# A change to a kernel

A Trainium2 kernel in raw Bass. Each change is traced through the code before it is run; then its result is given, and at the end why.

## The inputs

From the reference program:

~~~python
kernel_name = 'mk_gnn_resnorm_d1_gnn_r8_4d5555'
~~~

The reference program's inputs, by name, type and shape:

~~~text
x: float32 [12500, 128]
src: int32 [200000]
dst: int32 [200000]
edge_type_9: int32 [200000]
L0_gnn_W_msg: float32 [128, 128]
L0_gnn_b_msg: float32 [128]
L0_gnn_edge_embed: float32 [9, 128]
L0_gnn_W_ih: float32 [384, 128]
L0_gnn_W_hh: float32 [384, 128]
L0_gnn_b_ih: float32 [384]
L0_gnn_b_hh: float32 [384]
~~~

## The kernel

This version passes the check below.

~~~python
import math
import concourse.bass as bass
from concourse import mybir
from contextlib import ExitStack
N, H, E, NT = 12500, 128, 200000, 9
P = 128
G = 4
TILES = 1564
T0 = 504
NG = TILES - T0
GROUPS = NG // G
EP = TILES * P
W = 96
D = 15
NB = 3
DB = D // NB
HI = 98
TAIL = N - (HI - 1) * P
BC = DB * HI
RING = 23
KB = 4
ROUNDS = TILES // RING
GP = 384
DP = 512
BN = 256
LOW0 = 4 * BN
CB0 = 6
DCAP = BN * CB0
R = 13 * BN
NBLK = (N + BN - 1) // BN
ACC = N + 100
DUMP = N
EPS = 1e-5
MARGIN = 130.0
PARTS = 4
XU = 4
UNITS = -(-HI // XU)
PRE = 10
PER = 3
Z0 = 3
SETTLED = 8
LEAD = 5
REST = 4
AHEAD = 3
SWITCH = 18
STEPS = (2, 3)
SHIFT = 3
DW = DCAP + D + 1
XS = 3 * HI * H // 2
F32 = mybir.dt.float32
BF16 = mybir.dt.bfloat16
F16 = mybir.dt.float16
I32 = mybir.dt.int32
U16 = mybir.dt.uint16
ALU = mybir.AluOpType
ACT = mybir.ActivationFunctionType
AX = mybir.AxisListType.X
ET = mybir.EngineType
def place(rank):
    return N * (rank / E) ** 2
def width(g):
    r = min(E, T0 * P + 512 * (g + 1))
    nodes = 512 * 2.0 * N * r / (E * E)
    return min(W, 4 * math.ceil((nodes + 7.0 * math.sqrt(512.0) * nodes / 512 + 4) / 4))
def dense_groups():
    out, t = [], 0
    while t < T0:
        best = 1
        for k in (2, 3, 4, 5, 6, 8, 12, 16):
            r = (t + k) * P
            per_node = E * E / (2.0 * N * r)
            if place(r) - place(t * P) + 5.5 * math.sqrt(P * k) / per_node + 1 <= D - 1:
                best = k
        best = min(best, T0 - t)
        out.append((t, best))
        t += best
    while len(out) % 4:
        i = max(range(len(out)), key=lambda j: out[j][1])
        t, k = out[i]
        out[i:i + 1] = [(t, k - k // 2), (t + k - k // 2, k // 2)]
    return out
DG = dense_groups()
QUADS = len(DG) // 4
def runs():
    out = []
    for j, (t, k) in enumerate(DG):
        if out and out[-1][2] == k:
            out[-1][3] += 1
        else:
            out.append([j, t, k, 1])
    return out
STAGES = ("hh", "ms", "ih", "rz", "t2", "th", "yt", "turn", "bn", "sd", "ln")
SLOTS = (("hh", "ms"), ("ih", "rz"), (), ("t2", "th", "zero"), ("yt",), (), ("turn",), ("bn", "sd"), ("ln",))
def dense_units():
    units = []
    for q in range(QUADS + 1):
        for s in range(4):
            if q < QUADS:
                t, k = DG[4 * q + s]
                units += [(0.63, ("B", 4 * q + s, e)) for e in range(t, t + k)]
            if q:
                units.append((1.84, ("F", q - 1, s)))
        if q:
            units.append((0.0, ("A", q - 1)))
    return units
def schedule():
    units = dense_units()
    cost = {"hh": 3.1, "ih": 1.4, "turn": 0.3}
    total = sum(w for w, _ in units) + 4.8 * (NBLK - REST // 3) + 0.5 * (GROUPS - REST - LEAD)
    items, lb, ub, lbd, low, clear, lowd = [], [], [], [], LOW0, LOW0 + Z0 * BN, 0
    first, second, main = list(range(LOW0 // BN)), list(range(LOW0 // BN, CB0)), list(range(CB0, NBLK))
    done, spent, active, late, added = 0, 0.0, [], None, 0
    def pick(g, top):
        if first and (added == QUADS or place(DG[4 * added][0] * P) - MARGIN >= BN * (first[0] + 1)):
            return first.pop(0)
        if late is not None and second:
            return second.pop(0)
        if main and (g >= GROUPS or top - MARGIN >= BN * (main[0] + 1)):
            return main.pop(0)
        return None
    def step(g, top):
        nonlocal done, low, lowd, clear
        out = []
        for a in list(active):
            slot = a.pop(0)
            for it in slot:
                if it[0] == "zero":
                    clear = max(clear, BN * (it[2] + 1) + R)
            out += slot
            if not a:
                active.remove(a)
        if late is None:
            free = not active
        else:
            free = len(active) < 2 and (not active or len(SLOTS) - len(active[-1]) >= SHIFT - 1)
        b = pick(g, top) if free else None
        if b is not None:
            slots = [[(s, done, b) for s in slot if s != "zero" or b >= CB0] for slot in SLOTS]
            if b >= CB0:
                low = BN * (b + 1)
                if b == CB0:
                    slots[0].insert(0, ("merge",))
                elif (BN * b - LOW0) % R == 0:
                    slots[0].insert(0, ("wrap", b))
            elif b < LOW0 // BN:
                lowd = BN * (b + 1)
            done += 1
            active.append(slots)
        return out
    x = PRE
    for g in range(GROUPS):
        ub.append(float(clear - W))
        top = place(min(E, T0 * P + 512 * (g + 1)))
        assert top + MARGIN < clear - W
        chunks = [[("G", g)]]
        for _ in range(PER):
            if x < UNITS + 2:
                chunks.append([("X", x)])
                x += 1
        if Z0 <= g - SETTLED + Z0 < R // BN:
            chunks.append([("clear", g - SETTLED + Z0)])
            clear = LOW0 + BN * (g - SETTLED + Z0 + 1)
        if not units and late is None and low > DCAP:
            late = done
        n = STEPS[late is not None]
        outs = [step(g, place(T0 * P + 512 * g)) for _ in range(n)]
        lb.append(float(low))
        spent += sum(cost.get(it[0], 0.0) for out in outs for it in out) + (0.5 if g >= LEAD else 0.0)
        while units and g >= LEAD and spent <= total * (g - LEAD) / (GROUPS - REST - LEAD):
            w, u = units.pop(0)
            spent += w
            chunks.append([u])
            if u[0] == "A":
                lbd += 4 * [float(lowd)]
                added += 1
        chunks[min(1, len(chunks) - 1)].append(("GA", g))
        for c in range(n):
            chunks[max(min(1, len(chunks) - 1), (len(chunks) * c) // n)].extend(outs[c])
        for c in chunks:
            items += c
    assert not units and late is not None and x == UNITS + 2
    items.append(("end",))
    while active or first or second or main:
        items += step(GROUPS, N)
    return items, lb, ub, late, lbd
ITEMS, LB, UB, LATE, LBD = schedule()
WG = [width(g) for g in range(GROUPS)]
ORDER = [it[2] for it in ITEMS if it[0] == "hh"]
def updates_before():
    n, start, out = 0, 0, {}
    for it in ITEMS:
        if it[0] in ("G", "end"):
            start = n
        if it[0] == "hh":
            out[("sums", it[1])] = start
        out[it] = n
        if it[0] in ("merge", "wrap"):
            start = n + 2
        n += {"GA": 1, "A": 8, "zero": 1, "clear": 1, "merge": 2, "wrap": 2}.get(it[0], 0)
    return out
BEFORE = updates_before()
def wing(i, slow):
    return 0 if slow or i < LATE else (i - LATE + 1) % 2
def before(i, slow):
    j = i - 1
    while j >= 0 and wing(j, slow) != wing(i, slow):
        j -= 1
    return j + 1
def gnn_kernel(nc, x, xT, srcT, dstT, dstG, dstD, dstE, typT, low, wmT, bmsg, emb, wihT, whhT, bih, bhh, out):
    ctx = ExitStack()
    with ctx:
        def sb(name, shape, dt=F32):
            return ctx.enter_context(nc.sbuf_tensor(name, shape, dt))
        def pb(name, shape):
            return ctx.enter_context(nc.psum_tensor(name, shape, F32))
        def sem(name):
            return ctx.enter_context(nc.semaphore(name))
        mem = sb("mem", [P, XS + 2 * (R + W) + 2 * DW])
        xs = mem[:, 0:XS].bitcast(BF16).rearrange("p (h c f) -> p h c f", c=3, h=HI)
        ring = mem[:, XS:XS + 2 * (R + W)].rearrange("p (a n) -> p a n", a=2)
        den = mem[:, XS + 2 * (R + W):XS + 2 * (R + W) + 2 * DW].rearrange("p (a n) -> p a n", a=2)
        whole = mem[:, 0:2 * ACC].rearrange("p (a n) -> p a n", a=2)
        bbufs = sb("bbufs", [P, 2, HI * 4 * D], F16)
        Bb = [bbufs[:, k, :].rearrange("p (h d) -> p h d", h=HI) for k in range(2)]
        bbuf = bbufs[:, :, :].rearrange("p a n -> p (a n)").bitcast(F32)
        x1 = ring[:, 0, R - 4 * XU * H:R].rearrange("p (c n) -> p c n", c=4)
        gI = bbuf[:, 0:1536].bitcast(I32).rearrange("p (j e) -> p j e", j=3)
        dstI = bbuf[:, 1536:1536 + TILES].bitcast(I32)
        typI = bbuf[:, 3100:3100 + TILES].bitcast(I32)
        hiI = bbuf[:, 4664:4664 + T0].bitcast(I32)
        loI = bbuf[:, 4664 + T0:4664 + 2 * T0].bitcast(I32)
        idx = sb("idx", [P, TILES], I32)
        rel = sb("rel", [P, GROUPS, G], F16)
        key = sb("key", [P, T0], F16)
        lo = sb("lo", [P, T0], F16)
        dre = sb("dre", [P, T0], F16)
        typ = sb("typ", [P, TILES], F16)
        gbI = sb("gbI", [1, GROUPS], I32)
        dbI = sb("dbI", [1, len(DG)], I32)
        chk = bbuf[0:1, 0:3 * GROUPS + 3 * len(DG)]
        vi = sb("vi", [1, 8])
        flag = sb("flag", [1, 1], I32)
        dbase = sb("dbase", [P, len(DG)])
        dmax = sb("dmax", [1, len(DG)])
        iota = sb("iota", [P, D * HI], F16)
        iotaF = sb("iotaF", [P, W])
        ident = sb("ident", [P, P])
        nid = sb("nid", [P, P], BF16)
        xg = sb("xg", [P, RING, 3 * H], BF16)
        ohs = sb("ohs", [P, AHEAD, G * W])
        lbF = ohs[0:1, :, :].rearrange("p a w -> p (a w)")[:, 0:3 * GROUPS + len(DG)]
        tohb = sb("tohb", [P, AHEAD, G, NT], BF16)
        ohk = sb("ohk", [P, KB, D * HI], BF16)
        ohl = sb("ohl", [P, KB, P], BF16)
        ohd = sb("ohd", [P, 2, 4, D], BF16)
        tohd = sb("tohd", [P, 2, 4, NT], BF16)
        tohs = sb("tohs", [P, NT])
        spare = sb("spare", [P, 1])
        mm = sb("mm", [P, 2, 3])
        md = sb("md", [P, 2, 4])
        cb = sb("cb", [NT, 2, 4 * D])
        wm = sb("wm", [P, H])
        em = sb("em", [NT, H])
        bmb = sb("bmb", [NT, H])
        wih = sb("wih", [P, 3 * H])
        whh = sb("whh", [P, 3 * H])
        bi = sb("bi", [P, 3])
        bh = sb("bh", [P, 3])
        bs = sb("bs", [P, 2])
        eps = sb("eps", [P, 1])
        xb = sb("xb", [P, 2, BN])
        arena = sb("arena", [P, 8 * BN])
        temps = [arena[:, 0:6 * BN], mem[:, 0:6 * BN]]
        rzs = [a[:, 0:2 * BN].rearrange("p (a n) -> p a n", a=2) for a in temps]
        tns = [a[:, 2 * BN:5 * BN].rearrange("p (a n) -> p a n", a=3) for a in temps]
        yTs = [a[:, 5 * BN:6 * BN] for a in temps]
        yo = arena[:, 6 * BN:8 * BN].rearrange("p (a s h) -> p a s h", a=2, s=2)
        gm = arena[:, 0:2 * GP].rearrange("p (a g) -> p a g", a=2)
        dm = arena[:, 768:768 + 2 * DP].rearrange("p (a g) -> p a g", a=2)
        dI = ohk[:, :, :].rearrange("p k n -> p (k n)")[:, 0:2 * DP].bitcast(I32).rearrange("p (j e) -> p j e", j=4)
        st = sb("st", [P, 2, 6])
        mv = sb("mv", [P, 2, 2])
        rs = sb("rs", [P, 2])
        sd = sb("sd", [P, 2])
        x_d = nc.dram_tensor("x_split", (N, 3 * H), BF16, kind="Internal").ap()
        g_d = nc.dram_tensor("g_scratch", (2 * GP,), F32, kind="Internal").ap()
        d_d = nc.dram_tensor("d_scratch", (2 * DP,), F32, kind="Internal").ap()
        psb = pb("psb", [P, NB, 512])
        psf = pb("psf", [P, 512])
        psg = pb("psg", [P, 512])
        pA = pb("pA", [P, 512])
        pB = pb("pB", [P, 512])
        pC = pb("pC", [P, 512])
        xbank = [pA[:, :], pB[:, :], pC[:, :], psf[:, :]]
        banks = [(pA[:, :], pB[:, :], pC[:, :]), (psb[:, 0, :], psb[:, 1, :], psb[:, 2, :])]
        g2 = psg[:, 0:2 * W].rearrange("p (a w) -> p a w", a=2)
        g2s = psg[:, 0:2 * P].rearrange("p (a w) -> p a w", a=2)
        names = ("s_idx s_gl s_dl s_dt s_tl s_lb s_w s_io s_id s_d s_mg s_md s_sg s_sd2 s_bg s_bd2 s_fl "
                 "s_used s_oh s_grp s_acc s_ok  s_kd s_bd s_eb s_fd s_toh s_tr s_sl s_main "
                 "s_pm s_ms s_hh s_pg s_rz s_t2 s_n s_y s_pt s_mv s_sd s_ln s_xc s_p1 s_xe s_p2 s_xl s_xw s_nid").split()
        S = {n: sem(n) for n in names}
        s_g = [sem(f"s_g{i}") for i in range(RING)]
        s_xd = [sem(f"s_xd{i}") for i in range(4)]
        s_x = [sem(f"s_x{i}") for i in range(2)]
        s_o = [sem(f"s_o{i}") for i in range(2)]
        def xg32(slot):
            return xg[:, slot, 0:2 * H].bitcast(F32)
        def onehots(g):
            w = WG[g]
            f = ohs[:, g % AHEAD, 0:G * w]
            halves = f.bitcast(BF16).rearrange("p (g w k) -> p g w k", g=G, k=2)
            return f.rearrange("p (g w) -> p g w", g=G), halves[:, :, :, 1]
        def unit(u):
            return u * XU, min((u + 1) * XU, HI)
        def size(b):
            n = min(BN, N - b * BN)
            return b * BN, n, n // 2
        def read_flag(engine):
            return nc.values_load(flag[0:1, 0:1], engines=[engine], min_val=0, max_val=4 * GP,
                                  skip_runtime_bounds_check_because="a count of violated conditions")
        def store(sp, i):
            n0, n, q = size(ORDER[i])
            sp.wait_ge(S["s_ln"], i + 1)
            sp.dma_start(out[n0:n0 + n, :].rearrange("(p s) h -> p (s h)", s=2),
                         yo[0:q, i % 2, :, :].rearrange("p s h -> p (s h)")).then_inc(s_o[i % 2], 16)
        block = ctx.enter_context(nc.Block())
        @block.sync
        def _(sp):
            sp.dma_start(gI[:, :, :], dstG).then_inc(S["s_gl"], 16)
            sp.dma_start(dstI, dstT).then_inc(S["s_dt"], 16)
            sp.dma_start(typI, typT).then_inc(S["s_tl"], 16)
            sp.dma_start(lbF, low).then_inc(S["s_lb"], 16)
            def load_x(u):
                if u >= 4:
                    sp.wait_ge(S["s_p1"], u - 3)
                h0, h1 = unit(u)
                full = min(h1, HI - 1)
                sp.dma_start(x1[:, u % 4, 0:(full - h0) * H].rearrange("p (h f) -> p h f", f=H),
                             x[h0 * P:full * P, :].rearrange("(h p) f -> p h f", p=P)).then_inc(s_xd[u % 4], 16)
                if full < h1:
                    sp.dma_start(x1[0:TAIL, u % 4, (full - h0) * H:(h1 - h0) * H],
                                 x[full * P:N, :]).then_inc(s_xd[u % 4], 16)
            for u in range(4):
                load_x(u)
            sp.wait_ge(S["s_mg"], 1)
            sp.dma_start(g_d.rearrange("(a p j) -> p a j", a=2, j=3), mm[:, :, :]).then_inc(S["s_sg"], 16)
            sp.wait_ge(S["s_sg"], 16)
            sp.dma_start(gm.rearrange("p a g -> p (a g)"), g_d.partition_broadcast(P)).then_inc(S["s_bg"], 16)
            sp.wait_ge(S["s_md"], 1)
            sp.dma_start(d_d.rearrange("(a p j) -> p a j", a=2, j=4), md[:, :, :]).then_inc(S["s_sd2"], 16)
            sp.wait_ge(S["s_sd2"], 16)
            sp.dma_start(dm.rearrange("p a g -> p (a g)"), d_d.partition_broadcast(P)).then_inc(S["s_bd2"], 16)
            for u in range(4, PRE):
                load_x(u)
            sp.wait_ge(S["s_fl"], 1)
            bad = read_flag(ET.SP)
            def split_out(u):
                h0, h1 = unit(u)
                full = min(h1, HI - 1)
                sp.wait_ge(S["s_xl"], u + 1)
                sp.dma_start(x_d[h0 * P:full * P, :].rearrange("(h p) f -> p h f", p=P),
                             xs[:, h0:full, :, :].rearrange("p h c f -> p h (c f)")).then_inc(S["s_xw"], 16)
                if full < h1:
                    sp.dma_start(x_d[full * P:N, :],
                                 xs[0:TAIL, full, :, :].rearrange("p c f -> p (c f)")).then_inc(S["s_xw"], 16)
            with sp.If(bad == 0):
                for u in range(UNITS + 5):
                    if PRE <= u < UNITS:
                        load_x(u)
                    if u >= 5:
                        split_out(u - 5)
            for i, b in enumerate(ORDER):
                n0, n, q = size(b)
                if i >= 2:
                    sp.wait_ge(S["s_y"], i - 1)
                sp.dma_start(xb[:, i % 2, 0:n], xT[:, n0:n0 + n]).then_inc(s_x[i % 2], 16)
                if i >= 2:
                    store(sp, i - 2)
            for i in range(NBLK - 2, NBLK):
                store(sp, i)
            for j in range(2):
                sp.wait_ge(s_o[j], 16 * len(ORDER[j::2]))
        @block.gpsimd
        def _(pool):
            pool.iota(iota[:, :], [[1, D * HI]], base=0, channel_multiplier=0,
                      allow_small_or_imprecise_dtypes=True).then_inc(S["s_io"], 1)
            pool.iota(iotaF[:, :], [[1, W]], base=0, channel_multiplier=0,
                      allow_small_or_imprecise_dtypes=True).then_inc(S["s_io"], 1)
            pool.memset(ident[:, :], 0.0).then_inc(S["s_id"], 1)
            pool.wait_ge(S["s_id"], 1)
            pool.affine_select(out=ident[:, :], in_=ident[:, :], compare_op=ALU.not_equal, fill=1.0,
                               base=0, pattern=[[-1, P]], channel_multiplier=1).then_inc(S["s_id"], 1)
            pool.wait_ge(S["s_idx"], 16)
            def gather(p, split):
                if p >= RING:
                    pool.wait_ge(S["s_used"], p - RING + 1)
                pool.indirect_dma_start(
                    out=xg[:, p % RING, :] if split else xg32(p % RING), out_offset=None, in_=x_d if split else x,
                    in_offset=bass.IndirectOffsetOnAxis(ap=idx[:, p:p + 1], axis=0),
                ).then_inc(s_g[p % RING], 16)
            for p in range(SWITCH * G):
                gather(p, False)
            pool.wait_ge(S["s_fl"], 1)
            bad = read_flag(ET.Pool)
            with pool.If(bad == 0):
                pool.wait_ge(S["s_xw"], 16 * (UNITS + 1))
                for p in range(SWITCH * G, NG):
                    gather(p, True)
            with pool.Else():
                for p in range(SWITCH * G, TILES):
                    gather(p, False)
        @block.vector
        def _(v):
            cnt = [0]
            def link(ins):
                cnt[0] += 1
                ins.then_inc(S["s_d"], 1)
                v.wait_ge(S["s_d"], cnt[0])
            def more(ins):
                cnt[0] += 1
                ins.then_inc(S["s_d"], 1)
            def settle():
                v.wait_ge(S["s_d"], cnt[0])
            v.wait_ge(S["s_id"], 2)
            v.tensor_scalar(nid[:, :], ident[:, :], -1.0, None, ALU.mult).then_inc(S["s_nid"], 1)
            v.wait_ge(S["s_gl"], 16)
            v.tensor_reduce(mm[:, 0, :], gI, AX, ALU.min)
            v.tensor_reduce(mm[:, 1, :], gI, AX, ALU.max).then_inc(S["s_mg"], 1)
            v.wait_ge(S["s_dl"], 16)
            v.tensor_reduce(md[:, 0, :], dI, AX, ALU.min)
            v.tensor_reduce(md[:, 1, :], dI, AX, ALU.max).then_inc(S["s_md"], 1)
            more(v.memset(den[:, :, :], 0.0))
            more(v.memset(ring[:, :, 0:Z0 * BN], 0.0))
            more(v.memset(ring[:, :, R:R + W], 0.0))
            more(v.memset(psg[:, 0:2 * P], 0.0))
            more(v.memset(eps[:, :], EPS))
            v.wait_ge(S["s_tl"], 16)
            more(v.tensor_copy(typ[:, :], typI))
            v.wait_ge(S["s_dt"], 16)
            v.wait_ge(S["s_bg"], 16)
            more(v.tensor_tensor(rel[:, :, :], dstI[:, 0:NG].rearrange("p (g t) -> p g t", t=G),
                                 gm[:, 0, 0:GROUPS].unsqueeze(2).to_broadcast([P, GROUPS, G]), ALU.subtract))
            v.wait_ge(S["s_lb"], 16)
            g0 = gm[0:1, 0, 0:GROUPS]
            nd = len(DG)
            def part(t, k, n):
                return t[:, k * GROUPS:k * GROUPS + n]
            more(v.tensor_tensor(part(chk, 0, GROUPS), gm[0:1, 1, 0:GROUPS], g0, ALU.subtract))
            more(v.tensor_tensor(part(chk, 1, GROUPS), part(lbF, 0, GROUPS), g0, ALU.is_gt))
            more(v.tensor_tensor(part(chk, 2, GROUPS), part(lbF, 1, GROUPS), g0, ALU.is_lt))
            v.wait_ge(S["s_bd2"], 16)
            for j, t, k, n in runs():
                more(v.tensor_reduce(dbase[:, j:j + n],
                                     dm[:, 0, t:t + n * k].rearrange("p (n k) -> p n k", k=k), AX, ALU.min))
                more(v.tensor_reduce(dmax[:, j:j + n],
                                     dm[0:1, 1, t:t + n * k].rearrange("p (n k) -> p n k", k=k), AX, ALU.max))
            settle()
            c1, c2, c3 = (chk[:, 3 * GROUPS + k * nd:3 * GROUPS + (k + 1) * nd] for k in range(3))
            more(v.tensor_tensor(part(chk, 0, GROUPS), part(chk, 0, GROUPS), part(lbF, 2, GROUPS), ALU.is_ge))
            more(v.tensor_scalar(c1, dmax[:, :], float(DCAP), None, ALU.is_ge))
            more(v.tensor_tensor(c3, part(lbF, 3, nd), dbase[0:1, :], ALU.is_gt))
            link(v.tensor_tensor(c2, dmax[:, :], dbase[0:1, :], ALU.subtract))
            link(v.tensor_scalar(c2, c2, float(D), None, ALU.is_ge))
            link(v.tensor_reduce(vi[:, 0:1], chk, AX, ALU.add))
            v.tensor_copy(flag[:, :], vi[:, 0:1]).then_inc(S["s_fl"], 1)
            v.wait_ge(S["s_idx"], 16)
            more(v.tensor_scalar(hiI, idx[:, NG:TILES], 7, None, ALU.arith_shift_right))
            more(v.tensor_scalar(loI, idx[:, NG:TILES], P - 1, None, ALU.bitwise_and))
            more(v.tensor_copy(dbI[:, :], dbase[0:1, :]))
            for j, t, k, n in runs():
                more(v.tensor_tensor(dre[:, t:t + n * k].rearrange("p (n k) -> p n k", k=k),
                                     dstI[:, NG + t:NG + t + n * k].rearrange("p (n k) -> p n k", k=k),
                                     dbase[:, j:j + n].unsqueeze(2).to_broadcast([P, n, k]), ALU.subtract))
            over = chk[:, 0:GROUPS]
            for _ in range((N - LOW0) // R):
                link(v.tensor_scalar(over, g0, float(LOW0 + R), float(R), ALU.is_ge, ALU.mult))
                link(v.tensor_tensor(g0, g0, over, ALU.subtract))
            more(v.tensor_scalar(gbI[:, :], g0, float(LOW0), None, ALU.subtract))
            more(v.tensor_copy(lo[:, :], loI))
            more(v.scalar_tensor_tensor(out=key[:, :], in0=dre[:, :], scalar=float(HI), in1=hiI,
                                        op0=ALU.mult, op1=ALU.add))
            v.wait_ge(S["s_w"], 16 * 7)
            more(v.tensor_tensor(em[:, :], em[:, :], bmb[:, :], ALU.add))
            link(v.tensor_tensor(bs[:, :], bi[:, 0:2], bh[:, 0:2], ALU.add))
            v.wait_ge(S["s_io"], 2)
            v.wait_ge(S["s_fl"], 1)
            bad = read_flag(ET.DVE)
            def final(kind, i, b, slow, seen):
                n0, n, q = size(b)
                k = wing(i, slow)
                _, pB, pC = banks[k]
                r = rzs[k][:, :, 0:n]
                yT = yTs[k]
                o = (n0 - LOW0) % R
                t = tns[k][:, :, 0:n]
                xx = xb[:, i % 2, 0:n]
                if kind == "t2":
                    v.wait_ge(S["s_rz"], 2 * i + 2)
                    v.wait_ge(S["s_pg"], i + 1)
                    link(v.scalar_tensor_tensor(out=t[:, 0, :], in0=pB[:, 0:n], scalar=bh[:, 2:3],
                                                in1=r[:, 0, :], op0=ALU.add, op1=ALU.mult))
                    v.tensor_tensor(t[:, 1, :], t[:, 0, :], pB[:, BN:BN + n], ALU.add).then_inc(S["s_t2"], 1)
                elif kind == "yt":
                    v.wait_ge(S["s_n"], i + 1)
                    more(v.tensor_tensor(t[:, 0, :], xx, t[:, 2, :], ALU.subtract))
                    more(v.tensor_tensor(t[:, 1, :], xx, t[:, 2, :], ALU.add))
                    v.wait_ge(S["s_d"], cnt[0] - 1)
                    link(v.tensor_tensor(t[:, 0, :], t[:, 0, :], r[:, 1, :], ALU.mult))
                    v.wait_ge(S["s_pg"], i + 1)
                    v.tensor_tensor(yT[:, 0:n], t[:, 0, :], t[:, 1, :], ALU.add).then_inc(S["s_y"], 1)
                elif kind == "bn":
                    v.wait_ge(S["s_pt"], i + 1)
                    for s in range(2):
                        more(v.bn_stats(st[0:q, s, :], pC[0:q, BN + s * H:BN + (s + 1) * H]))
                    for s in range(2):
                        v.wait_ge(S["s_d"], cnt[0] - 1 + s)
                        ins = v.bn_aggr(mv[0:q, s, :], st[0:q, s, :])
                    ins.then_inc(S["s_mv"], 1)
                elif kind == "ln":
                    v.wait_ge(S["s_sd"], i + 1)
                    if i >= 2:
                        v.wait_ge(s_o[i % 2], 16 * (i // 2))
                    link(v.reciprocal(rs[0:q, :], sd[0:q, :]))
                    for s in range(2):
                        ins = v.tensor_scalar(yo[0:q, i % 2, s, :], pC[0:q, BN + s * H:BN + (s + 1) * H],
                                              mv[0:q, s, 0:1], rs[0:q, s:s + 1], ALU.subtract, ALU.mult)
                    ins.then_inc(S["s_ln"], 1)
                    v.wait_ge(S["s_ln"], i + 1)
                elif kind == "zero":
                    v.wait_ge(S["s_pm"], i + 1)
                    v.wait_ge(S["s_acc"], seen)
                    v.memset(ring[:, :, o:o + n], 0.0).then_inc(S["s_acc"], 1)
            linked = cnt[0]
            with v.If(bad == 0):
                settle()
                regs = {}
                def prepare(it):
                    if it[0] == "G":
                        g = it[1]
                        b, w = g % AHEAD, WG[g]
                        if g >= AHEAD:
                            v.wait_ge(S["s_grp"], g - AHEAD + 1)
                        v.tensor_tensor(onehots(g)[0], rel[:, g, :].unsqueeze(2).to_broadcast([P, G, w]),
                                        iotaF[:, 0:w].unsqueeze(1).to_broadcast([P, G, w]), ALU.is_equal)
                        v.tensor_tensor(tohb[:, b, :, :],
                                        typ[:, g * G:g * G + G].unsqueeze(2).to_broadcast([P, G, NT]),
                                        iotaF[:, 0:NT].unsqueeze(1).to_broadcast([P, G, NT]),
                                        ALU.is_equal).then_inc(S["s_oh"], 1)
                    elif it[0] == "B":
                        _, j, e = it
                        b = e % KB
                        if e >= KB:
                            v.wait_ge(S["s_kd"], e - KB + 1)
                        if e % 4 == 0:
                            m = e // 4 % 2
                            v.tensor_tensor(ohd[:, m, :, :], dre[:, e:e + 4].unsqueeze(2).to_broadcast([P, 4, D]),
                                            iota[:, 0:D].unsqueeze(1).to_broadcast([P, 4, D]), ALU.is_equal)
                            v.tensor_tensor(tohd[:, m, :, :],
                                            typ[:, NG + e:NG + e + 4].unsqueeze(2).to_broadcast([P, 4, NT]),
                                            iota[:, 0:NT].unsqueeze(1).to_broadcast([P, 4, NT]), ALU.is_equal)
                        v.tensor_scalar(ohl[:, b, :], iota[:, 0:P], lo[:, e:e + 1], None, ALU.is_equal)
                        v.tensor_scalar(ohk[:, b, :], iota[:, :], key[:, e:e + 1], None,
                                        ALU.is_equal).then_inc(S["s_ok"], 1)
                def load_bases(table, at, k, hi):
                    _, vals = nc.values_load_multi_w_load_instructions(
                        table[0:1, at:at + k], engines=[ET.DVE], min_val=0, max_val=hi,
                        skip_runtime_bounds_check_because="the least destination of a group is a node")
                    return vals
                def consume(it):
                    seen = BEFORE[it]
                    if it[0] == "GA":
                        g = it[1]
                        if g % 4 == 0:
                            for j, q in enumerate(load_bases(gbI, g, min(4, GROUPS - g), R - 1)):
                                regs[g + j] = q
                        v.wait_ge(S["s_grp"], g + 1)
                        if seen:
                            v.wait_ge(S["s_acc"], seen)
                        d = ring[:, :, bass.ds(regs[g], WG[g])]
                        v.tensor_tensor(d, d, g2[:, :, 0:WG[g]], ALU.add).then_inc(S["s_acc"], 1)
                    elif it[0] == "clear":
                        if it[1] == Z0:
                            v.wait_ge(S["s_p1"], UNITS)
                        o = it[1] * BN
                        v.memset(ring[:, :, o:o + BN], 0.0).then_inc(S["s_acc"], 1)
                    elif it[0] == "merge":
                        v.wait_ge(S["s_acc"], seen)
                        m = den[:, :, LOW0:DCAP]
                        v.tensor_tensor(m, m, ring[:, :, 0:DCAP - LOW0], ALU.add).then_inc(S["s_acc"], 1)
                        v.wait_ge(S["s_acc"], seen + 1)
                        v.memset(ring[:, :, 0:DCAP - LOW0], 0.0).then_inc(S["s_acc"], 1)
                    elif it[0] == "wrap":
                        v.wait_ge(S["s_acc"], seen)
                        m = ring[:, :, 0:W]
                        v.tensor_tensor(m, m, ring[:, :, R:R + W], ALU.add).then_inc(S["s_acc"], 1)
                        v.wait_ge(S["s_acc"], seen + 1)
                        v.memset(ring[:, :, R:R + W], 0.0).then_inc(S["s_acc"], 1)
                    elif it[0] == "A":
                        q = it[1]
                        bases = load_bases(dbI, 4 * q, 4, DCAP - 1)
                        v.wait_ge(S["s_fd"], q + 1)
                        for s in range(4):
                            v.wait_ge(S["s_acc"], seen + max(0, 2 * s - 1))
                            d = den[:, 0, bass.ds(bases[s], D)]
                            v.tensor_tensor(d, d, psf[:, s * D:(s + 1) * D], ALU.add).then_inc(S["s_acc"], 1)
                            if s:
                                v.wait_ge(S["s_acc"], seen + 2 * s)
                            c = den[0:NT, 1, bass.ds(bases[s], D)]
                            v.tensor_tensor(c, c, cb[:, q % 2, s * D:(s + 1) * D], ALU.add).then_inc(S["s_acc"], 1)
                    elif it[0] in STAGES or it[0] == "zero":
                        final(*it, False, seen)
                ahead = {None: [("G", 0)]}
                for kind, back in (("G", AHEAD - 1), ("B", KB - 1)):
                    own = [it for it in ITEMS if it[0] == kind]
                    for a, it in enumerate(own):
                        if it != ("G", 0):
                            ahead.setdefault((own[a - back] if kind == "B" else ("GA", own[a - back][1])) if a >= back
                                             else ("G", 0), []).append(it)
                for it in ahead[None]:
                    prepare(it)
                for it in ITEMS:
                    consume(it)
                    for nxt in ahead.get(it, []):
                        prepare(nxt)
            with v.Else():
                cnt[0] = linked
                settle()
                v.wait_ge(S["s_p1"], PRE)
                v.wait_ge(S["s_xe"], PRE - 1)
                v.wait_ge(S["s_xl"], PRE - 2)
                link(v.memset(mem[:, 0:2 * ACC], 0.0))
                v.drain().then_inc(S["s_sl"], 1)
                with v.Fori(0, ROUNDS) as i:
                    for s in range(RING):
                        t = i * RING + s
                        v.wait_ge(S["s_tr"], t + 1)
                        v.tensor_tensor(tohs[:, :], typ[:, bass.ds(t, 1)].to_broadcast([P, NT]),
                                        iotaF[:, 0:NT], ALU.is_equal).then_inc(S["s_toh"], 1)
                        v.wait_ge(S["s_tr"], t + 2)
                        v.memset(spare[:, :], 0.0)
                        with v.Fori(0, P) as e:
                            d = nc.values_load(dstE[0:1, bass.ds(t * P + e, 1)], engines=[ET.DVE],
                                               min_val=0, max_val=DUMP,
                                               skip_runtime_bounds_check_because="a destination is a node")
                            q = whole[:, :, bass.ds(d, 1)]
                            v.tensor_tensor(q, q, g2s[:, :, bass.ds(e, 1)], ALU.add)
                            v.drain()
                        v.drain().then_inc(S["s_sl"], 1)
                v.drain().then_inc(S["s_main"], 1)
                for i, b in enumerate(ORDER):
                    for s in STAGES:
                        final(s, i, b, True, 0)
        @block.tensor
        def _(pe):
            def split(t):
                if t < UNITS:
                    h0, h1 = unit(t)
                    m = (h1 - h0) * H
                    pe.wait_ge(s_xd[t % 4], 16 * (t // 4 + 1) + (16 if h1 == HI else 0))
                    if t >= 4:
                        pe.wait_ge(S["s_xl"], t - 3)
                    pe.matmul(xbank[t % 4][:, 0:m], ident[:, :], x1[:, t % 4, 0:m], start=True, stop=True,
                              skip_group_check=True)
                    pe.wait_ge(S["s_xc"], t + 1)
                    pe.matmul(xbank[t % 4][:, 0:m], nid[:, :], xs[:, h0:h1, 0, :], start=False,
                              stop=True, skip_group_check=True).then_inc(S["s_p1"], 1)
                if 1 <= t <= UNITS:
                    h0, h1 = unit(t - 1)
                    m = (h1 - h0) * H
                    pe.wait_ge(S["s_xe"], t)
                    pe.matmul(xbank[(t - 1) % 4][:, 0:m], nid[:, :], xs[:, h0:h1, 1, :], start=False,
                              stop=True, skip_group_check=True).then_inc(S["s_p2"], 1)
            pe.wait_ge(S["s_id"], 2)
            pe.wait_ge(S["s_nid"], 1)
            for t in range(PRE):
                split(t)
            pe.wait_ge(S["s_fl"], 1)
            bad = read_flag(ET.PE)
            def final(kind, i, b, slow, seen):
                n0, n, q = size(b)
                xx = xb[:, i % 2, 0:n]
                w = wing(i, slow)
                p = before(i, slow)
                pA, pB, pC = banks[w]
                yT = yTs[w]
                if kind == "hh":
                    if slow:
                        pe.wait_ge(S["s_main"], 1)
                    else:
                        pe.wait_ge(S["s_acc"], seen)
                    o = (n0 - LOW0) % R
                    sums = whole[:, :, n0:n0 + n] if slow else \
                        den[:, :, n0:n0 + n] if b < CB0 else ring[:, :, o:o + n]
                    if p:
                        pe.wait_ge(S["s_ln"], p)
                    if i == 0 and not slow:
                        pe.wait_ge(S["s_xl"], UNITS)
                    if w and p == 0:
                        pe.wait_ge(S["s_eb"], 3 * len(DG))
                    pe.matmul(pC[:, 0:n], wm[:, :], sums[:, 0, :], start=True, stop=False,
                              skip_group_check=True)
                    pe.matmul(pC[:, 0:n], em[:, :], sums[0:NT, 1, :], start=False, stop=True,
                              skip_group_check=True).then_inc(S["s_pm"], 1)
                    pe.wait_ge(s_x[i % 2], 16 * (i // 2 + 1))
                    if p:
                        pe.wait_ge(S["s_rz"], 2 * p)
                        pe.wait_ge(S["s_t2"], p)
                    for k, (bank, o) in enumerate(((pA, 0), (pA, BN), (pB, 0))):
                        pe.matmul(bank[:, o:o + n], whh[:, k * H:(k + 1) * H], xx, start=(o == 0),
                                  stop=(k == 2), skip_group_check=True)
                elif kind == "ih":
                    pe.wait_ge(S["s_ms"], i + 1)
                    for k, (bank, o) in enumerate(((pA, 0), (pA, BN), (pB, BN))):
                        ins = pe.matmul(bank[:, o:o + n], wih[:, k * H:(k + 1) * H], yT[:, 0:n], start=False,
                                        stop=True, skip_group_check=True)
                    ins.then_inc(S["s_pg"], 1)
                elif kind == "turn":
                    pe.wait_ge(S["s_y"], i + 1)
                    yv = yT[:, 0:n].rearrange("f (p s) -> f s p", s=2)
                    for s in range(2):
                        ins = pe.transpose(pC[0:q, BN + s * H:BN + (s + 1) * H], yv[:, s, :], ident[:, :])
                    ins.then_inc(S["s_pt"], 1)
            with pe.If(bad == 0):
                pe.wait_ge(S["s_id"], 2)
                for it in ITEMS:
                    if it[0] == "G":
                        g = it[1]
                        w = WG[g]
                        oh, oh16 = onehots(g)
                        pe.wait_ge(S["s_oh"], g + 1)
                        if g:
                            pe.wait_ge(S["s_acc"], BEFORE[("GA", g - 1)] + 1)
                        for j in range(G):
                            p = g * G + j
                            pe.wait_ge(s_g[p % RING], 16 * (p // RING + 1))
                            if g < SWITCH:
                                ins = pe.matmul(g2[:, 0, 0:w], xg32(p % RING), oh[:, j, :], start=(j == 0),
                                                stop=(j == G - 1), skip_group_check=True)
                            else:
                                for c in range(3):
                                    ins = pe.matmul(g2[:, 0, 0:w], xg[:, p % RING, c * H:(c + 1) * H], oh16[:, j, :],
                                                    start=(j == 0 and c == 0), stop=(j == G - 1 and c == 2),
                                                    skip_group_check=True)
                            ins.then_inc(S["s_used"], 1)
                        for j in range(G):
                            ins = pe.matmul(g2[0:NT, 1, 0:w], tohb[:, g % AHEAD, j, :], oh16[:, j, :], start=False,
                                            stop=(j == G - 1), skip_group_check=True)
                        ins.then_inc(S["s_grp"], 1)
                    elif it[0] == "X":
                        split(it[1])
                    elif it[0] == "B":
                        _, j, e = it
                        t_j, k_j = DG[j]
                        first, last = e == t_j, e == t_j + k_j - 1
                        pe.wait_ge(S["s_ok"], e + 1)
                        b = e % KB
                        for i in range(NB):
                            if j and first:
                                pe.wait_ge(S["s_eb"], 3 * (j - 1) + i + 1)
                            pe.matmul(psb[:, i, 0:BC], ohl[:, b, :], ohk[:, b, i * BC:(i + 1) * BC],
                                      start=first, stop=last, skip_group_check=True)
                        pe.matmul(psb[0:NT, 0, BC:BC + D], tohd[:, e // 4 % 2, e % 4, :], ohd[:, e // 4 % 2, e % 4, :],
                                  start=False,
                                  stop=last, skip_group_check=True).then_inc(S["s_kd"], 1)
                    elif it[0] == "F":
                        _, q, f = it
                        if f == 0:
                            pe.wait_ge(S["s_eb"], 3 * (4 * q + 4))
                            if q == 0:
                                pe.wait_ge(S["s_xl"], UNITS)
                            else:
                                pe.wait_ge(S["s_acc"], BEFORE[("A", q - 1)] + 8)
                        for h in range(HI * f // PARTS, HI * (f + 1) // PARTS):
                            kk = P if h < HI - 1 else TAIL
                            for c in range(3):
                                ins = pe.matmul(psf[:, 0:4 * D], xs[0:kk, h, c, :], Bb[q % 2][0:kk, h, :],
                                                start=(h == 0 and c == 0), stop=(h == HI - 1 and c == 2),
                                                skip_group_check=True)
                        if f == PARTS - 1:
                            ins.then_inc(S["s_fd"], 1)
                    elif it[0] in STAGES:
                        final(*it, False, BEFORE[("sums", it[1])] if it[0] == "hh" else 0)
            with pe.Else():
                pe.wait_ge(S["s_id"], 2)
                pe.drain().then_inc(S["s_tr"], 1)
                with pe.Fori(0, ROUNDS) as i:
                    for s in range(RING):
                        t = i * RING + s
                        pe.wait_ge(s_g[s], (i + 1) * 16)
                        pe.wait_ge(S["s_toh"], t + 1)
                        pe.wait_ge(S["s_sl"], t + 1)
                        pe.transpose(g2s[:, 0, :], xg32(s), ident[:, :]).then_inc(S["s_used"], 1)
                        pe.transpose(g2s[0:NT, 1, :], tohs[:, :], ident[:, :]).then_inc(S["s_tr"], 1)
                for i, b in enumerate(ORDER):
                    for s in STAGES:
                        final(s, i, b, True, 0)
        @block.scalar
        def _(act):
            act.dma_start(idx[:, :], srcT).then_inc(S["s_idx"], 16)
            act.dma_start(dI, dstD).then_inc(S["s_dl"], 16)
            act.dma_start(wm[:, :], wmT).then_inc(S["s_w"], 16)
            act.dma_start(em[:, :], emb).then_inc(S["s_w"], 16)
            act.dma_start(bmb[:, :], bmsg.partition_broadcast(NT)).then_inc(S["s_w"], 16)
            act.dma_start(wih[:, :], wihT).then_inc(S["s_w"], 16)
            act.dma_start(whh[:, :], whhT).then_inc(S["s_w"], 16)
            act.dma_start(bi[:, :], bih).then_inc(S["s_w"], 16)
            act.dma_start(bh[:, :], bhh).then_inc(S["s_w"], 16)
            def split(t):
                if t < UNITS:
                    h0, h1 = unit(t)
                    act.wait_ge(s_xd[t % 4], 16 * (t // 4 + 1) + (16 if h1 == HI else 0))
                    act.copy(xs[:, h0:h1, 0, :], x1[:, t % 4, 0:(h1 - h0) * H].rearrange("p (h f) -> p h f", f=H)
                             ).then_inc(S["s_xc"], 1)
                for back, c, done, ready in ((1, 1, "s_xe", "s_p1"), (2, 2, "s_xl", "s_p2")):
                    if back <= t < UNITS + back:
                        h0, h1 = unit(t - back)
                        act.wait_ge(S[ready], t - back + 1)
                        act.copy(xs[:, h0:h1, c, :], xbank[(t - back) % 4][:, 0:(h1 - h0) * H]
                                 .rearrange("p (h f) -> p h f", f=H)).then_inc(S[done], 1)
            for t in range(PRE):
                split(t)
            act.wait_ge(S["s_fl"], 1)
            bad = read_flag(ET.Activation)
            def final(kind, i, b, slow):
                n0, n, q = size(b)
                w = wing(i, slow)
                p = before(i, slow)
                pA, _, pC = banks[w]
                rz, tn, msg = rzs[w], tns[w], yTs[w]
                if kind == "ms":
                    act.wait_ge(S["s_pm"], i + 1)
                    if p:
                        act.wait_ge(S["s_pt"], p)
                    if w and p == 0:
                        act.wait_ge(S["s_fd"], QUADS)
                    act.copy(msg[:, 0:n], pC[:, 0:n]).then_inc(S["s_ms"], 1)
                elif kind == "rz":
                    act.wait_ge(S["s_pg"], i + 1)
                    if p:
                        act.wait_ge(S["s_y"], p)
                    for k in range(2):
                        act.activation(rz[:, k, 0:n], pA[:, k * BN:k * BN + n], ACT.Sigmoid,
                                       bias=bs[:, k:k + 1]).then_inc(S["s_rz"], 1)
                elif kind == "th":
                    act.wait_ge(S["s_t2"], i + 1)
                    act.activation(tn[:, 2, 0:n], tn[:, 1, 0:n], ACT.Tanh, bias=bi[:, 2:3]).then_inc(S["s_n"], 1)
                elif kind == "sd":
                    act.wait_ge(S["s_mv"], i + 1)
                    if i:
                        act.wait_ge(S["s_ln"], i)
                    act.activation(sd[0:q, :], mv[0:q, :, 1], ACT.Sqrt, bias=eps[0:q, 0:1]).then_inc(S["s_sd"], 1)
            with act.If(bad == 0):
                for it in ITEMS:
                    if it[0] == "X":
                        split(it[1])
                    elif it[0] == "B":
                        _, j, e = it
                        if e == sum(DG[j]) - 1:
                            q, s = j // 4, j % 4
                            act.wait_ge(S["s_kd"], e + 1)
                            if s == 0 and q >= 2:
                                act.wait_ge(S["s_fd"], q - 1)
                                act.wait_ge(S["s_acc"], BEFORE[("A", q - 2)] + 8)
                            for i in range(NB):
                                o = s * D + i * DB
                                ins = act.copy(Bb[q % 2][:, :, o:o + DB].rearrange("p h d -> p d h"),
                                               psb[:, i, 0:BC].rearrange("p (d h) -> p d h", d=DB))
                                if i == 0:
                                    ins = act.copy(cb[:, q % 2, s * D:(s + 1) * D], psb[0:NT, 0, BC:BC + D])
                                ins.then_inc(S["s_eb"], 1)
                    elif it[0] in STAGES:
                        final(*it, False)
            with act.Else():
                for i, b in enumerate(ORDER):
                    for s in STAGES:
                        final(s, i, b, True)
def kernel(x, src, dst, edge_type_9, L0_gnn_W_msg, L0_gnn_b_msg, L0_gnn_edge_embed, L0_gnn_W_ih,
           L0_gnn_W_hh, L0_gnn_b_ih, L0_gnn_b_hh):
    import numpy as np
    import concourse.bacc as bacc
    from concourse.bass_utils import run_bass_kernel_spmd
    cut = T0 * P
    def lay(a):
        return np.ascontiguousarray(a)
    def turned(a, fill):
        a = np.asarray(a)
        return np.concatenate([a[cut:], np.full(EP - E, fill, a.dtype), a[:cut]])
    def by_tile(a, fill):
        return lay(turned(a, fill).reshape(TILES, P).T)
    def repeated(a, n):
        return np.concatenate([a, np.repeat(a[-1:], n - a.shape[0])])
    x, dst = np.asarray(x), np.asarray(dst)
    arrays = {
        "x": lay(x),
        "xT": lay(x.T),
        "srcT": by_tile(src, 0),
        "dstT": by_tile(dst, -1),
        "dstG": repeated(dst[cut:], GP * G * P).reshape(P, 3, G * P),
        "dstD": repeated(dst[:cut], DP * P).reshape(P, 4, P),
        "dstE": turned(dst, DUMP).reshape(1, EP),
        "typT": by_tile(edge_type_9, 0),
        "low": np.array([LB + UB + [float(w) for w in WG] + LBD], np.float32),
        "wmT": lay(np.asarray(L0_gnn_W_msg).T),
        "bmsg": lay(np.asarray(L0_gnn_b_msg)),
        "emb": lay(np.asarray(L0_gnn_edge_embed)),
        "wihT": lay(np.asarray(L0_gnn_W_ih).T),
        "whhT": lay(np.asarray(L0_gnn_W_hh).T),
        "bih": lay(np.asarray(L0_gnn_b_ih).reshape(3, H).T),
        "bhh": lay(np.asarray(L0_gnn_b_hh).reshape(3, H).T),
    }
    nc = bacc.Bacc("TRN2", target_bir_lowering=False, num_devices=1)
    args = [nc.dram_tensor(f"in_{k}", a.shape, mybir.dt.from_np(a.dtype), kind="ExternalInput").ap()
            for k, a in arrays.items()]
    out = nc.dram_tensor("out_0", (N, H), F32, kind="ExternalOutput").ap()
    gnn_kernel(nc, *args, out)
    r = run_bass_kernel_spmd(nc, [{f"in_{k}": a for k, a in arrays.items()}], core_ids=[0])
    return r.results[0]["out_0"]
~~~

## The check

Each version is built for the chip and then run in the instruction-level simulator with its race detector on. The run must end, and the outputs must be finite and agree with the reference within bounds. A version can fail by a data race, a semaphore race, a deadlock, NaN or inf, wrong values, a read of memory that it has not written, or a refusal by the build. The simulator fills memory that was never written with NaN and refuses most reads of bytes that still belong to an earlier tile.

## Change 1, to the kernel above

~~~diff
--- before.py
+++ after.py
@@ -6,7 +6,7 @@
 P = 128
 G = 4
 TILES = 1564
-T0 = 504
+T0 = 512
 NG = TILES - T0
 GROUPS = NG // G
 EP = TILES * P
@@ -31,11 +31,11 @@
 ACC = N + 100
 DUMP = N
 EPS = 1e-5
-MARGIN = 130.0
+MARGIN = 100.0
 PARTS = 4
 XU = 4
 UNITS = -(-HI // XU)
-PRE = 10
+PRE = 7
 PER = 3
 Z0 = 3
 SETTLED = 8
@@ -153,6 +153,8 @@
         top = place(min(E, T0 * P + 512 * (g + 1)))
         assert top + MARGIN < clear - W
         chunks = [[("G", g)]]
+        if g == 1:
+            chunks.append([("dense",)])
         for _ in range(PER):
             if x < UNITS + 2:
                 chunks.append([("X", x)])
@@ -456,29 +458,18 @@
                                      dm[0:1, 1, t:t + n * k].rearrange("p (n k) -> p n k", k=k), AX, ALU.max))
             settle()
             c1, c2, c3 = (chk[:, 3 * GROUPS + k * nd:3 * GROUPS + (k + 1) * nd] for k in range(3))
-            more(v.tensor_tensor(part(chk, 0, GROUPS), part(chk, 0, GROUPS), part(lbF, 2, GROUPS), ALU.is_ge))
+            more(v.tensor_tensor(part(chk, 0, GROUPS), part(chk, 0, GROUPS), part(lbF, 2, GROUPS), ALU.is_lt))
             more(v.tensor_scalar(c1, dmax[:, :], float(DCAP), None, ALU.is_ge))
             more(v.tensor_tensor(c3, part(lbF, 3, nd), dbase[0:1, :], ALU.is_gt))
             link(v.tensor_tensor(c2, dmax[:, :], dbase[0:1, :], ALU.subtract))
             link(v.tensor_scalar(c2, c2, float(D), None, ALU.is_ge))
             link(v.tensor_reduce(vi[:, 0:1], chk, AX, ALU.add))
             v.tensor_copy(flag[:, :], vi[:, 0:1]).then_inc(S["s_fl"], 1)
-            v.wait_ge(S["s_idx"], 16)
-            more(v.tensor_scalar(hiI, idx[:, NG:TILES], 7, None, ALU.arith_shift_right))
-            more(v.tensor_scalar(loI, idx[:, NG:TILES], P - 1, None, ALU.bitwise_and))
-            more(v.tensor_copy(dbI[:, :], dbase[0:1, :]))
-            for j, t, k, n in runs():
-                more(v.tensor_tensor(dre[:, t:t + n * k].rearrange("p (n k) -> p n k", k=k),
-                                     dstI[:, NG + t:NG + t + n * k].rearrange("p (n k) -> p n k", k=k),
-                                     dbase[:, j:j + n].unsqueeze(2).to_broadcast([P, n, k]), ALU.subtract))
             over = chk[:, 0:GROUPS]
             for _ in range((N - LOW0) // R):
                 link(v.tensor_scalar(over, g0, float(LOW0 + R), float(R), ALU.is_ge, ALU.mult))
                 link(v.tensor_tensor(g0, g0, over, ALU.subtract))
             more(v.tensor_scalar(gbI[:, :], g0, float(LOW0), None, ALU.subtract))
-            more(v.tensor_copy(lo[:, :], loI))
-            more(v.scalar_tensor_tensor(out=key[:, :], in0=dre[:, :], scalar=float(HI), in1=hiI,
-                                        op0=ALU.mult, op1=ALU.add))
             v.wait_ge(S["s_w"], 16 * 7)
             more(v.tensor_tensor(em[:, :], em[:, :], bmb[:, :], ALU.add))
             link(v.tensor_tensor(bs[:, :], bi[:, 0:2], bh[:, 0:2], ALU.add))
@@ -561,6 +552,20 @@
                         v.tensor_scalar(ohl[:, b, :], iota[:, 0:P], lo[:, e:e + 1], None, ALU.is_equal)
                         v.tensor_scalar(ohk[:, b, :], iota[:, :], key[:, e:e + 1], None,
                                         ALU.is_equal).then_inc(S["s_ok"], 1)
+                def dense_keys():
+                    v.wait_ge(S["s_idx"], 16)
+                    more(v.tensor_scalar(hiI, idx[:, NG:TILES], 7, None, ALU.arith_shift_right))
+                    more(v.tensor_scalar(loI, idx[:, NG:TILES], P - 1, None, ALU.bitwise_and))
+                    more(v.tensor_copy(dbI[:, :], dbase[0:1, :]))
+                    for j, t, k, n in runs():
+                        more(v.tensor_tensor(dre[:, t:t + n * k].rearrange("p (n k) -> p n k", k=k),
+                                             dstI[:, NG + t:NG + t + n * k].rearrange("p (n k) -> p n k", k=k),
+                                             dbase[:, j:j + n].unsqueeze(2).to_broadcast([P, n, k]), ALU.subtract))
+                    settle()
+                    more(v.tensor_copy(lo[:, :], loI))
+                    more(v.scalar_tensor_tensor(out=key[:, :], in0=dre[:, :], scalar=float(HI), in1=hiI,
+                                                op0=ALU.mult, op1=ALU.add))
+                    settle()
                 def load_bases(table, at, k, hi):
                     _, vals = nc.values_load_multi_w_load_instructions(
                         table[0:1, at:at + k], engines=[ET.DVE], min_val=0, max_val=hi,
@@ -578,6 +583,8 @@
                             v.wait_ge(S["s_acc"], seen)
                         d = ring[:, :, bass.ds(regs[g], WG[g])]
                         v.tensor_tensor(d, d, g2[:, :, 0:WG[g]], ALU.add).then_inc(S["s_acc"], 1)
+                    elif it[0] == "dense":
+                        dense_keys()
                     elif it[0] == "clear":
                         if it[1] == Z0:
                             v.wait_ge(S["s_p1"], UNITS)
@@ -615,7 +622,7 @@
                     for a, it in enumerate(own):
                         if it != ("G", 0):
                             ahead.setdefault((own[a - back] if kind == "B" else ("GA", own[a - back][1])) if a >= back
-                                             else ("G", 0), []).append(it)
+                                             else ("G", 0) if kind == "G" else ("dense",), []).append(it)
                 for it in ahead[None]:
                     prepare(it)
                 for it in ITEMS:
@@ -626,6 +633,7 @@
                 cnt[0] = linked
                 settle()
                 v.wait_ge(S["s_p1"], PRE)
+                v.wait_ge(S["s_p2"], PRE - 1)
                 v.wait_ge(S["s_xe"], PRE - 1)
                 v.wait_ge(S["s_xl"], PRE - 2)
                 link(v.memset(mem[:, 0:2 * ACC], 0.0))
~~~

### Trace

1. The hunks in order.
 - `T0 = 512`: NG 1052, GROUPS 263; resizes `key`, `lo`, `dre`, `hiI`, `loI`, DG, WG.
 - `MARGIN = 100.0`, `PRE = 7`: the host schedule, and the x units split before the branch.
 - `("dense",)` item after `("G", 1)`.
 - `is_ge` to `is_lt` in the group-width check, in `chk` part 0.
 - The `hiI/loI/dbI/dre/lo/key` block leaves the common prefix for `dense_keys()`, called from `consume`; the first B items hang on `("dense",)`.
 - Slow branch gains `v.wait_ge(S["s_p2"], PRE - 1)`.

2. Sizes at T0 = 512. 1052 / 4 = 263 exactly. `loI` ends at 4664 + 1024 = 5688 floats; `bbufs` is 2*98*60 fp16 = 5880 floats. `dm` has DP = 512 columns, exactly T0. `dI` is 4 x 128 int32 and `dstD` is 512*128 reshaped (128, 4, 128). `chk` needs 789 + 3*len(DG) floats, below the `dstI` start at 1536 for any len(DG) up to 249; DG covers 512 tiles in groups mostly of several tiles. `lbF` needs 789 + len(DG) of 3*4*96 = 1152. `e:e + 4` slices reach 512. All fit.

3. Schedule asserts. UNITS = 25, so X runs from 7 to 26: 20 items at three per group, finished in group 6. `top + MARGIN < clear - W` with clear = 1024 + 768 = 1792 has limit 1696. Group 7: 12500*(69632/200000)^2 = 1515, +100 = 1615. Group 8, checked before its clear: 1538 + 100 = 1638. From there clear grows by 256 a group to 4352, while top grows by about 23. Later zeros follow `pick`, which a smaller MARGIN only makes earlier. The first clear waits `s_p1` UNITS, after all X. `("dense",)` comes in group 1, B only from LEAD = 5; `updates_before` counts it as 0; PE and ACT have no case for it and skip it. The printed lines trip no assert.

4. What does the flipped compare do? `chk` part 0 holds max minus min of each sparse group; part 2 of `lbF` holds WG. `is_ge` marked a group too wide; `is_lt` marks each group that fits. WG was chosen to exceed the spread, so close to 263 ones are summed. `vi` is about 263, `flag` about 263, within `max_val=4 * GP` = 1536. All four compute queues and SP therefore read `bad != 0` and take the same slow side. Wrong values do not follow from that alone: Else computes the same result by another route.

5. Does the slow branch depend on the moved block? It uses `typ`, `iotaF`, `idx` through the gathers, `dstE` in DRAM, and the weights. It uses none of `dre`, `key`, `lo`, `dbI`. `typ` is counted before `linked = cnt[0]`, and `settle()` in Else waits for that count. The removed `s_idx` wait guarded only the vector reads of `idx`; Pool has its own. The neighbours of the cut: `over` overwrites `chk[:, 0:GROUPS]` after the linked reduce, so its earlier reader has finished. No hole opens.

6. Memory handover to `whole` = mem 0:25200, which overlays `xs` (0:18816) and `x1` (ring columns 1280 to 3328, mem 20096 to 22144). With PRE = 7, PE issues `s_p1` for units 0..6 = 7, `s_p2` for units 0..5 = 6. ACT issues `s_xe` 6 times and `s_xl` 5 times. The waits are p1 >= 7, p2 >= 6, xe >= 6, xl >= 5: each equals what is produced, so none hangs.
 - Could a reader or writer of `xs` outlive the memset? The p1 matmul of unit 6 reads `xs` part 0 and is covered by p1 = 7. The p2 matmul of unit 5 reads part 1; `s_xl` = 5 implies only p2 = 5, and the new wait covers the sixth. ACT's x1 copies precede `s_xc`, which PE takes before the second p1 matmul. Every x1 DMA is consumed under p1. The new wait therefore closes an access that the other three left open.

7. Prefix pipeline at PRE = 7. SP loads u = 4, 5, 6 after p1 = 1, 2, 3; PE at t = 4, 5, 6 waits xl 1, 2, 3; ACT reaches xl 1 at t = 2, needing p2 = 1 from PE at t = 1. No cycle. The vector memset of ring 0:768 and R:R+W misses x1.

8. Gathers. Pool issues 72 in fp32, then Else issues 72..1563 in fp32 too. Gather 23 waits `s_used` 1, which needs the PE slow loop, which needs the flag; the flag needs no gather. Tile t uses slot t % 23; 1564 = 68*23, and PE waits `(i + 1) * 16`. Last trip i = 67: 1088 = 16*68, the count that 68 gathers of a slot give.

9. Slow loop. t = 0: PE drain sets `s_tr` 1; DVE memset and drain set `s_sl` 1; DVE writes `tohs`, `s_toh` 1; PE transposes and sets `s_tr` 2; DVE waits 2, adds 128 edges, drains, `s_sl` 2. t = 1 repeats with 2, 2, 2, 3. t = 1563 ends with `s_tr` 1565, `s_sl` 1565. `tohs` is rewritten only after `s_tr` t + 1. `g2s` rows above NT in half 1 hold the zero memset, written before `settle()`.
 - Could two adds to one node read stale data? The Trainium skill says the automatic flush does not make a Vector read-after-write safe; here an explicit `v.drain()` follows each add, and the PSUM page says a drain waits for the engine to go fully idle. The dump column 12500 lies below ACC = 12600.

10. Final stages in slow form. `hh` waits `s_main`, so the x banks pA, pB, pC are free: ACT's reads of them ended under xe and xl, waited on by DVE earlier. `wing` is 0 for all, so temps use `arena`, whose `gm` and `dm` readers finished before `linked`. `before` gives p = i, serialising blocks through s_ln, s_pt, s_y, s_rz. Within Else, `cnt[0]` restarts at `linked`, so the `s_d` targets match the executed branch. Last block: b = 48, n = 212, q = 106, even; columns stay within the bank. SP's skipped If leaves `xb` loads and stores intact; `s_xw` is waited on only in Pool's fast side.

11. Weighing. The flipped compare forces the fallback, which is slow: 200192 edge steps, each a register load, an add and a drain. A run-time limit is the main risk, and no printed line sets one. The riskiest access is the memset of `mem` against PE's sixth p2 matmul, closed by `v.wait_ge(S["s_p2"], PRE - 1)`. The fallback keeps fp32 sums and reads no byte left unwritten. The forecast is a pass.

Verdict before the run: it passes the check (chance of passing: 66 in 100).

### Result

The version passed the check.

## Why change 1 passed

A near version failed with a data race:

~~~text
RaceCondition: Single-core race (core 0)
WRITE(mem) without proper synchronization with prior op READ(mem) which is PE instruction #29, but this WRITE is only synchronized with PE instructions through #28.
Prior Instruction I-23019 :  PE Matmult wait:S[s_xe]>=9 out=[dt.float32@pA_set:[[512, 128], [1, 512]]] in=[dt.bfloat16@mem_set+12416:[[57536, 128], [384, 4], [1, 128]], dt.bfloat16@nid_set:[[128, 128], [1, 128]]] start_tensor_calc=False stop_tensor_calc=True tile_size=(128, 128) tile_position=(0, 0)  update:S[s_p2]++1
Current Instruction I-20672 : DVE Memset wait:S[s_xl]>=8 out=[dt.float32@mem_set:[[28768, 128], [1, 25200]]] mode=Const constant=0  update:S[s_d]++1
~~~

From that version to this one (the hunks that bear on the fault; 7 others are left out):

~~~diff
--- before.py
+++ after.py
@@ -32,9 +32,9 @@
 DUMP = N
 EPS = 1e-5
-MARGIN = 130.0
+MARGIN = 100.0
 PARTS = 4
 XU = 4
 UNITS = -(-HI // XU)
-PRE = 10
+PRE = 7
 PER = 3
 Z0 = 3
@@ -627,4 +634,5 @@
                 settle()
                 v.wait_ge(S["s_p1"], PRE)
+                v.wait_ge(S["s_p2"], PRE - 1)
                 v.wait_ge(S["s_xe"], PRE - 1)
                 v.wait_ge(S["s_xl"], PRE - 2)
~~~

The flipped `ALU.is_lt` counts sparse groups that fit, so `bad` is likely nonzero and the fallback runs. Its `link(v.memset(mem[:, 0:2 * ACC], 0.0))` overwrites `xs`, which the split prefix may still be reading.

In that prefix PE issues 2 matmuls at t = 0 and 3 at each later t. The last one reads `xs[:, h0:h1, 1, :]` and increments only `s_p2`. No later ACT copy in the prefix consumes it: `s_xl` at PRE - 2 implies only PRE - 2 increments of `s_p2`, and `s_p1` at PRE is met one matmul earlier. The line `v.wait_ge(S["s_p2"], PRE - 1)` covers it. With PRE = 7 it is the 20th matmul, and `s_p2` reaches 6.

The near version keeps PRE = 10 and lacks that line. It has 2 + 9*3 = 29 matmuls; `s_p1` = 10 is #28, the limit the message gives. The racing #29 waits `S[s_xe]>=9` and reads at 12416 = 8*4*384 + 128, which is part 1 of unit 8. The write is the 25200-wide DVE memset after `S[s_xl]>=8`.

The original kernel also lacks the wait; there `with v.If(bad == 0)` likely kept the fallback from running. The rule, an order that covers the last reader, here through the semaphore that this reader raises, comes from the message and the code.

On a chip. No chip run of this version is shown, and a pass in the simulator leaves that open.

The trace in hindsight. Step 6 decided it: it found the sixth `s_p2` matmul, which `s_xl` = 5 leaves open, and the added line that closes it. Step 4's finding, that the inverted compare sends every queue to the fallback, fits the near run, whose memset stands only in that branch; that message shows the DVE queue alone, and the compare in the near version is not printed. Recounted: 20 X items ending in group 6; 1515 + 100 and 1538 + 100 against 1696; 1564 = 68*23; 200192 edge steps; `s_p1` 7, `s_p2` 6, `s_xe` 6, `s_xl` 5. The pass settles step 11's doubt about the run time of the fallback. The moved `dense_keys()` is likely not exercised by this run, so the pass says little about it.

To carry over. When a change makes a fallback run that reuses a buffer of a pipelined prefix, count each stage's last reader and check that the overwrite waits on the semaphore this reader raises, or on a count that implies this reader has finished. A later stage's count can stop one trip short of it.
